# A change to a kernel

A Trainium2 kernel in Tile for eight cores. Each change is traced through the code before it is run; then its result is given, and at the end why.

## The inputs

From the reference program:

~~~python
kernel_name = 'mk_adaln_d1_jaxref_r8_edb1f9'
~~~

The reference program's inputs, by name, type and shape, before any split over the cores:

~~~text
L0_attn_x: bfloat16 [1, 2048, 256]
L0_attn_A_log: bfloat16 [256, 16]
L0_attn_D_param: bfloat16 [256]
L0_attn_x_proj_w: bfloat16 [160, 256]
L0_attn_dt_proj_w: bfloat16 [256, 128]
L0_attn_dt_proj_b: bfloat16 [256]
L0_ffn_gate_w: bfloat16 [704, 256]
L0_ffn_up_w: bfloat16 [704, 256]
L0_ffn_down_w: bfloat16 [256, 704]
L0_ffn_gate_s: bfloat16 [704]
L0_ffn_up_s: bfloat16 [704]
L0_ffn_down_s: bfloat16 [256]
L0_c: bfloat16 [1, 256]
L0_wmod: bfloat16 [256, 1536]
~~~

## The kernel

This version passes the check below.

~~~python
import numpy as np
import concourse.bass as bass
import concourse.tile as tile
from concourse import mybir
DT = mybir.dt
ALU = mybir.AluOpType
AF = mybir.ActivationFunctionType
AX = mybir.AxisListType
F32, BF = DT.float32, DT.bfloat16
NI = 704
IT = [(i * 128, 128) for i in range(5)] + [(640, 64)]
ALL = [list(range(8))]
def input_shard_spec():
    return {"L0_attn_x": (None, ("core_a", "core_b", "hbm"), None)}
def kernel(tc, ins, outs):
    nc = tc.nc
    V, S, P, T, Y = nc.vector, nc.scalar, nc.gpsimd, nc.tensor, nc.sync
    out = outs[0]
    x = ins["L0_attn_x"][0]
    mask_tab = nc.inline_tensor(np.tril(np.ones((8, 8), np.float32), -1), name="mask_tab")
    pid = nc.sync.partition_id()
    with tc.sbuf_pool(name="sb", bufs=1) as sb, tc.psum_pool(name="ps", bufs=1) as ps, \
            tc.tile_pool(name="dr", bufs=1, space=bass.MemoryType.DRAM) as dr:
        def t(shape, dt, name):
            return sb.tile(shape, dt, name=name)
        everyS = t([128, 8, 2], F32, "everyS")
        everyH = [t([128, 8, 16], F32, "everyH%d" % h) for h in range(2)]
        full = [t([128, 8, 256], BF, "full%d" % j) for j in range(2)]
        shared = [everyS[:], everyH[0][:], everyH[1][:], full[0][:], full[1][:]]
        eng = mybir.EngineType
        with tc.manual_schedule(engines={eng.PE, eng.DVE, eng.Activation, eng.Pool, eng.SP}):
            xt = t([128, 2, 256], BF, "xt")
            wmod = t([128, 2, 1536], BF, "wmod")
            ccol = t([128, 2], BF, "ccol")
            dtw = t([128, 2, 128], BF, "dtw")
            xpw = t([128, 256], BF, "xpw")
            bcw = t([32, 256], BF, "bcw")
            alog = t([128, 2, 16], BF, "alog")
            dtb = t([1, 256], BF, "dtb")
            dpar = t([128, 2], BF, "dpar")
            mask = t([128, 8], F32, "mask")
            sc = t([128, 2, 6], BF, "sc")
            dns = t([128, 2], BF, "dns")
            wn = {nm: t([128, 6, 256], BF, nm + "w") for nm in ("gate", "up")}
            dwn = t([128, 2, NI], BF, "dwn")
            ident = t([128, 128], BF, "ident")
            zeros = t([128, 512], BF, "zeros")
            ones = t([1, 256], BF, "ones")
            mhalf = t([128, 2], F32, "mhalf")
            dumi = t([1, 1], F32, "dumi")
            dumo = t([1, 8], F32, "dumo")
            apr = [t([128, 16, 128], F32, "apr%d" % h) for h in range(2)]
            hs = [t([128, 16, 128], BF, "hs%d" % h) for h in range(2)]
            E = [t([128, 16, 130], BF, "E%d" % h) for h in range(2)]
            wa = [t([128, 16, 128], BF, "wa%d" % h) for h in range(2)]
            qq = [t([128, 16, 128], BF, "qq%d" % h) for h in range(2)]
            ae = [t([128, 16, 128], BF, "ae%d" % h) for h in range(2)]
            G = [t([128, 16, 128], BF, "G%d" % h) for h in range(2)]
            ch = [[t([128, 16, 128], BF, "ch%d%d" % (h, j)) for j in range(2)] for h in range(2)]
            ec = [[t([128, 16, 128], BF, "ec%d%d" % (h, j)) for j in range(2)] for h in range(2)]
            sendH = [t([128, 16], F32, "sendH%d" % h) for h in range(2)]
            hc = [t([128, 16], F32, "hc%d" % h) for h in range(2)]
            hw = [t([128, 16, 8], F32, "hw%d" % h) for h in range(2)]
            dH = [t([128, 16, 128], BF, "dH%d" % h) for h in range(2)]
            W = t([128, 2, 16, 8], F32, "W")
            gT = {nm: t([128, 2, 768], BF, nm + "T") for nm in ("gate", "up")}
            py = [ps.tile([128, 256], F32, name="py%d" % j, tag="py%d" % j, bufs=1) for j in range(2)]
            def pa():
                return ps.tile([128, 512], F32, name="pa", tag="pa", bufs=3)
            def pb():
                return ps.tile([128, 512], F32, name="pb", tag="pb", bufs=2)
            def pm():
                return ps.tile([128, 512], F32, name="pm", tag="pm", bufs=1)
            def fl(ap):
                return ap.rearrange("p a b -> p (a b)")
            def diag(out_ap, col, n):
                P.affine_select(out=out_ap, in_=col.unsqueeze(2).to_broadcast([128, n, 128]), compare_op=ALU.is_equal,
                                fill=0.0, base=0, pattern=[[0, n], [-1, 128]], channel_multiplier=1)
            V.memset(sc[:], 0.0)
            wmv = ins["L0_wmod"].rearrange("(k p) n -> p k n", p=128)
            Y.dma_start(out=xt[:], in_=x.rearrange("(p two) d -> p two d", two=2))
            S.dma_start(out=dtw[:], in_=ins["L0_attn_dt_proj_w"].rearrange("(k p) r -> p k r", p=128))
            P.dma_start(out=alog[:], in_=ins["L0_attn_A_log"].rearrange("(k p) n -> p k n", p=128))
            Y.dma_start(out=ccol[:], in_=ins["L0_c"].rearrange("o (k p) -> p (o k)", p=128))
            Y.dma_start(out=xpw[:], in_=ins["L0_attn_x_proj_w"][0:128, :])
            Y.dma_start(out=wmod[:, :, 0:512], in_=wmv[:, :, 0:512])
            Y.dma_start(out=bcw[:], in_=ins["L0_attn_x_proj_w"][128:160, :])
            Y.dma_start(out=dtb[:], in_=ins["L0_attn_dt_proj_b"][:].unsqueeze(0))
            Y.dma_start(out=wmod[:, :, 512:1536], in_=wmv[:, :, 512:1536])
            Y.dma_start(out=dpar[:], in_=ins["L0_attn_D_param"].rearrange("(k p) -> p k", p=128))
            Y.dma_start(out=dns[:], in_=ins["L0_ffn_down_s"].rearrange("(k p) -> p k", p=128))
            for j, nm in enumerate(("gate_s", "up_s")):
                s_ = ins["L0_ffn_" + nm]
                Y.dma_start(out=sc[:, j, 0:5], in_=s_[0:640].rearrange("(a p) -> p a", p=128))
                Y.dma_start(out=sc[0:64, j, 5:6], in_=s_[640:704].rearrange("(p o) -> p o", o=1))
            Y.dma_start(out=mask[:], in_=mask_tab[bass.ds(pid, 1), :].to_broadcast([128, 8]))
            V.memset(ident[:], 0.0)
            V.memset(zeros[:], 0.0)
            V.memset(mhalf[:], -0.5)
            V.memset(dumi[:], 0.0)
            V.memset(ones[:], 1.0)
            S.activation(out=dumo[:, 0:1], in_=dumi[:], func=AF.Exp)
            P.affine_select(out=ident[:], in_=ident[:], compare_op=ALU.not_equal, fill=1.0, base=0,
                            pattern=[[-1, 128]], channel_multiplier=1)
            for h in range(2):
                P.memset(apr[h][:, :, 0:1], 0.0)
                P.memset(E[h][:, :, 0:1], 1.0)
                P.memset(ch[h][0][:, :, 0:1], 0.0)
            for nm in ("gate", "up"):
                P.memset(gT[nm][:, :, 704:768], 0.0)
            def warm(k):
                for _ in range(k):
                    p = pm()
                    T.matmul(p[:], zeros[:, 0:128], zeros[:], start=True, stop=True)
            for j in range(2):
                T.matmul(py[j][:], zeros[:, 0:128], zeros[:, 0:256], start=True, stop=False, skip_group_check=True)
            warm(3)
            st = t([128, 2, 6], F32, "st")
            mv = t([128, 2, 2], F32, "mv")
            ve = t([128, 2], F32, "ve")
            rs = t([128, 2], F32, "rs")
            xn = t([128, 2, 256], BF, "xn")
            sg = t([128, 2], F32, "sg")
            cs = t([128, 2], BF, "cs")
            mod = t([128, 6, 2], F32, "mod")
            Aexp = t([128, 2, 16], F32, "Aexp")
            An = t([128, 2, 16], BF, "An")
            dA = [t([128, 16, 128], BF, "dA%d" % h) for h in range(2)]
            def modul(lo, hi, c):
                p = pm()
                for m in range(lo, hi):
                    for h in range(2):
                        for k in range(2):
                            c0 = m * 256 + h * 128
                            T.matmul(p[:, m * 2 + h:m * 2 + h + 1], wmod[:, k, c0:c0 + 128], cs[:, k:k + 1],
                                     start=(k == 0), stop=(k == 1))
                V.tensor_copy(out=mod[:, lo:hi, :].rearrange("p a b -> p (a b)"), in_=p[:, lo * 2:hi * 2])
                V.tensor_scalar(out=mod[:, c, :], in0=mod[:, c, :], scalar1=1.0, scalar2=None, op0=ALU.add)
            for j in range(2):
                V.bn_stats(out=st[:, j, :], in_=xt[:, j, :])
            for j in range(2):
                V.bn_aggr(out=mv[:, j, :], in_=st[:, j, :])
            V.tensor_scalar(out=ve[:], in0=mv[:, :, 1], scalar1=1e-5, scalar2=None, op0=ALU.add)
            P.tensor_tensor(out=rs[:], in0=ve[:], in1=mhalf[:], op=ALU.pow)
            S.activation(out=sg[:], in_=ccol[:], func=AF.Exp, scale=-1.0)
            V.tensor_scalar(out=sg[:], in0=sg[:], scalar1=1.0, scalar2=None, op0=ALU.add)
            V.reciprocal(out=sg[:], in_=sg[:])
            V.tensor_tensor(out=cs[:], in0=sg[:], in1=ccol[:], op=ALU.mult)
            for j in range(2):
                V.tensor_scalar(out=xn[:, j, :], in0=xt[:, j, :], scalar1=mv[:, j, 0:1], scalar2=rs[:, j:j + 1],
                                op0=ALU.subtract, op1=ALU.mult)
            dtwT = t([128, 256], BF, "dtwT")
            pw = ps.tile([128, 2, 128], BF, name="pw", tag="pb", bufs=2)
            for k in range(2):
                T.transpose(pw[:, k, :], dtw[:, k, :], ident[:])
            S.copy(out=dtwT[:], in_=fl(pw[:]))
            warm(1)
            S.activation(out=Aexp[:], in_=alog[:], func=AF.Exp)
            V.tensor_scalar(out=An[:], in0=Aexp[:], scalar1=-1.0, scalar2=None, op0=ALU.mult)
            diag(dA[0][:], An[:, 0, :], 16)
            w2 = t([128, 2, 256], BF, "w2")
            pq = pb()
            for k in range(2):
                T.matmul(pq[:, k * 256:(k + 1) * 256], xpw[:, k * 128:(k + 1) * 128], dtwT[:], start=True, stop=True)
            S.copy(out=fl(w2[:]), in_=pq[:])
            S.activation(out=dumo[:, 1:2], in_=Aexp[0:1, 0, 0:1], func=AF.Softplus)
            warm(1)
            modul(0, 2, 1)
            wbc = t([128, 2, 32], BF, "wbc")
            pw2 = ps.tile([128, 2, 32], BF, name="pw2", tag="pb", bufs=2)
            for k in range(2):
                T.transpose(pw2[:, k, :], bcw[:, k * 128:(k + 1) * 128], ident[0:32, 0:32])
            px = ps.tile([128, 2, 256], BF, name="px", tag="pa", bufs=3)
            for j in range(2):
                for h in range(2):
                    T.transpose(px[:, h, j * 128:(j + 1) * 128], xn[:, j, h * 128:(h + 1) * 128], ident[:])
            pd = pb()
            for h in range(2):
                T.matmul(pd[:, h * 256:(h + 1) * 256], dtb[:, h * 128:(h + 1) * 128], ones[:], start=(h == 0), stop=False, skip_group_check=True)
            warm(1)
            hT = t([128, 2, 256], BF, "hT")
            V.tensor_scalar(out=hT[:, 0, :], in0=px[:, 0, :], scalar1=mod[:, 1, 0:1], scalar2=mod[:, 0, 0:1],
                            op0=ALU.mult, op1=ALU.add)
            V.tensor_scalar(out=hT[:, 1, :], in0=px[:, 1, :], scalar1=mod[:, 1, 1:2], scalar2=mod[:, 0, 1:2],
                            op0=ALU.mult, op1=ALU.add)
            V.tensor_copy(out=wbc[:], in_=pw2[:])
            pbt = pm()
            for j in range(2):
                for k in range(2):
                    T.matmul(pbt[:, j * 32:(j + 1) * 32], hT[:, k, j * 128:(j + 1) * 128], wbc[:, k, :],
                             start=(k == 0), stop=(k == 1))
            bct = t([128, 2, 32], BF, "bct")
            V.tensor_copy(out=fl(bct[:]), in_=pbt[:, 0:64])
            for k in range(2):
                for h in range(2):
                    T.matmul(pd[:, h * 256:(h + 1) * 256], w2[:, k, h * 128:(h + 1) * 128], hT[:, k, :], start=False, stop=(k == 1), skip_group_check=True)
            dl = t([128, 2, 256], BF, "dl")
            S.activation(out=fl(dl[:]), in_=pd[:], func=AF.Softplus)
            S.activation(out=dumo[:, 2:3], in_=dl[0:1, 0, 0:1], func=AF.Exp)
            pcc = pb()
            for k in range(2):
                T.matmul(pcc[0:16, 0:256], wbc[:, k, 16:32], hT[:, k, :], start=(k == 0), stop=(k == 1))
            cc16 = t([16, 256], BF, "cc16")
            M = [t([128, 16, 128], BF, "M%d" % j) for j in range(2)]
            for q in range(2):
                for j in (1, 0):
                    diag(M[j][:, q * 8:q * 8 + 8, :], bct[:, j, q * 8:q * 8 + 8], 8)
            dx = t([128, 2, 256], BF, "dx")
            dxt = t([128, 2, 256], BF, "dxt")
            dsum = t([128, 2, 128], BF, "dsum")
            Sb = t([128, 2, 128], BF, "Sb")
            sendS = t([128, 2], F32, "sendS")
            cbm = t([128, 16], F32, "cbm")
            cb = t([128, 1], F32, "cb")
            dcb = t([128, 128], BF, "dcb")
            dD = t([128, 2, 128], BF, "dD")
            gt = t([128, 2, 2], F32, "gt")
            gm = t([128, 2, 2], F32, "gm")
            dsf = t([128, 2], F32, "dsf")
            ddn = t([128, 2, 128], BF, "ddn")
            z = t([128, 2, 128], BF, "z")
            dga = t([128, 2, 128], BF, "dga")
            mga = t([128, 2, 8], F32, "mga")
            dpg = t([128, 2], F32, "dpg")
            dsc = t([128, 2, 6, 128], BF, "dsc")
            Sm = t([128, 2, 8], F32, "Sm")
            Sp = t([128, 2, 8], F32, "Sp")
            with tc.collective(replica_groups=ALL, shared_outs=shared, sems=5) as cc:
                def bcast(i, dst, srcap, acq):
                    cc.remote_dma_broadcast_einops(dst, srcap, remote_sem=cc.sems[i], repeat="R p f -> S p R f")
                    cc.wait_inc(cc.sems[i], 16, acquire=[acq])
                def A1(g):
                    h, ns = g // 4, slice((g % 4) * 4, (g % 4) * 4 + 4)
                    pe = pa()
                    T.matmul(pe[:], dl[:, h, 128:256], fl(dA[h][:, ns, :]), start=True, stop=True)
                    S.activation(out=fl(wa[h][:, ns, :]), in_=pe[:], func=AF.Exp)
                def A2(g):
                    h, ns = g // 4, slice((g % 4) * 4, (g % 4) * 4 + 4)
                    pe = pa()
                    for n in range(4):
                        T.matmul(pe[:, n * 128:(n + 1) * 128], dA[h][:, (g % 4) * 4 + n, :], dsum[:, h, :], start=True, stop=True)
                    S.activation(out=apr[h][:, ns, 1:128], in_=pe[:].rearrange("p (n k) -> p n k", n=4)[:, :, 1:128], func=AF.Exp)
                def Q(g):
                    h, ns = g // 4, slice((g % 4) * 4, (g % 4) * 4 + 4)
                    V.tensor_tensor(out=qq[h][:, ns, :], in0=wa[h][:, ns, :],
                                    in1=dxt[:, 0:1, h * 128:(h + 1) * 128].to_broadcast([128, 4, 128]), op=ALU.mult)
                pps = {}
                def PP(g):
                    h, ns = g // 4, slice((g % 4) * 4, (g % 4) * 4 + 4)
                    pp = pps[g] = pb()
                    T.matmul(pp[:], dxt[:, 1, h * 128:(h + 1) * 128], fl(M[1][:, ns, :]), start=True, stop=False, skip_group_check=True)
                    for n in range(4):
                        m = (g % 4) * 4 + n
                        T.matmul(pp[:, n * 128:(n + 1) * 128], qq[h][:, m, :], M[0][:, m, :], start=False, stop=(n == 3), skip_group_check=True)
                def SC(g):
                    h, ns = g // 4, slice((g % 4) * 4, (g % 4) * 4 + 4)
                    V.tensor_tensor_scan(out=fl(hs[h][:, ns, :]), data0=fl(apr[h][:, ns, :]), data1=pps[g][:],
                                         initial=0.0, op0=ALU.mult, op1=ALU.add)
                def P2(g):
                    h, ns = g // 4, slice((g % 4) * 4, (g % 4) * 4 + 4)
                    pe = pa()
                    for n in range(4):
                        T.matmul(pe[:, n * 128:(n + 1) * 128], dA[h][:, (g % 4) * 4 + n, :], dl[:, h, 0:128], start=True, stop=True)
                    S.activation(out=fl(ae[h][:, ns, :]), in_=pe[:], func=AF.Exp)
                    pe = pa()
                    for n in range(4):
                        T.matmul(pe[:, n * 128:(n + 1) * 128], dA[h][:, (g % 4) * 4 + n, :], Sb[:, h, :], start=True, stop=True)
                    S.activation(out=E[h][:, ns, 1:129], in_=pe[:].rearrange("p (n k) -> p n k", n=4), func=AF.Exp)
                def mul(e, o, a, b, n0, n1):
                    e.tensor_tensor(out=o[:, n0:n1, :], in0=a[:, n0:n1, :], in1=b[:, n0:n1, :], op=ALU.mult)
                CR = t([128, 16, 256], BF, "CR")
                Co, Ce = CR[:, :, 128:256], CR[:, :, 0:128]
                def mG(e, h, n0, n1):
                    mul(e, G[h], ae[h], Ce, n0, n1)
                def mEC(e, h, j, n0, n1):
                    if j:
                        mul(e, ec[h][1], E[h][:, :, 1:129], Co, n0, n1)
                    else:
                        mul(e, ec[h][0], E[h][:, :, 0:128], G[h], n0, n1)
                def mCH(e, h, j, n0, n1):
                    if j:
                        mul(e, ch[h][1], hs[h], Co, n0, n1)
                    else:
                        mul(e, ch[h][0][:, :, 1:128], hs[h][:, :, 0:127], G[h][:, :, 1:128], n0, n1)
                def carry(h):
                    V.tensor_tensor(out=hw[h][:], in0=W[:, h], in1=everyH[h][:].rearrange("p j n -> p n j"), op=ALU.mult)
                    V.tensor_reduce(out=hc[h][:], in_=hw[h][:], op=ALU.add, axis=AX.X)
                V.tensor_tensor(out=dx[:], in0=dl[:], in1=hT[:], op=ALU.mult)
                V.tensor_tensor(out=dsum[:], in0=dl[:, :, 0:128], in1=dl[:, :, 128:256], op=ALU.add)
                V.tensor_copy(out=cc16[:], in_=pcc[0:16, 0:256])
                for nm in ("gate", "up"):
                    Y.dma_start(out=wn[nm][:, 0:5, :], in_=ins["L0_ffn_%s_w" % nm][0:640, :].rearrange("(a p) d -> p a d", p=128))
                cdr = dr.tile([16, 256], BF, name="cdr")
                Y.dma_start(out=cdr[:], in_=cc16[:])
                Y.dma_start(out=CR[:], in_=cdr[:].unsqueeze(0).to_broadcast([128, 16, 256]))
                for nm in ("gate", "up"):
                    Y.dma_start(out=wn[nm][0:64, 5, :], in_=ins["L0_ffn_%s_w" % nm][640:704, :])
                Y.dma_start(out=dwn[:], in_=ins["L0_ffn_down_w"].rearrange("(k p) i -> p k i", p=128))
                A1(0)
                pdx = ps.tile([128, 2, 256], BF, name="pdx", tag="pm", bufs=1)
                for j in range(2):
                    for h in range(2):
                        T.transpose(pdx[:, j, h * 128:(h + 1) * 128], dx[:, h, j * 128:(j + 1) * 128], ident[:])
                V.tensor_copy(out=dxt[:], in_=pdx[:])
                A2(0)
                A1(1)
                A2(1)
                Q(0)
                V.tensor_tensor(out=cbm[:], in0=bct[:, 0, 0:16], in1=bct[:, 0, 16:32], op=ALU.mult)
                Q(1)
                V.tensor_reduce(out=cb[:], in_=cbm[:], op=ALU.add, axis=AX.X)
                A1(2)
                PP(0)
                SC(0)
                A2(2)
                PP(1)
                for h in range(2):
                    V.tensor_tensor_scan(out=Sb[:, h, :], data0=dsum[:, h, :], data1=zeros[:, 0:128], initial=0.0, op0=ALU.add, op1=ALU.add)
                V.tensor_copy(out=sendS[:], in_=Sb[:, :, 127])
                diag(dA[1][:], An[:, 1, :], 16)
                bcast(0, everyS[:], sendS[:], everyS[:])
                diag(dsc[:].rearrange("p a b c -> p (a b) c"), fl(sc[:]), 12)
                Q(2)
                SC(1)
                A1(3)
                A2(3)
                PP(2)
                modul(2, 6, 4)
                P2(0)
                Q(3)
                SC(2)
                V.tensor_scalar(out=gt[:], in0=mod[:].rearrange("p (a three) h -> p a three h", three=3)[:, :, 2, :], scalar1=0.0, scalar2=2.0,
                                op0=ALU.is_ge, op1=ALU.mult)
                V.scalar_tensor_tensor(out=gm[:], in0=mod[:].rearrange("p (a three) h -> p a three h", three=3)[:, :, 2, :], scalar=-1.0, in1=mod[:].rearrange("p (a three) h -> p a three h", three=3)[:, :, 2, :], op0=ALU.mult, op1=ALU.max)
                V.tensor_scalar(out=gm[:], in0=gm[:], scalar1=0.25, scalar2=None, op0=ALU.max)
                V.scalar_tensor_tensor(out=gt[:], in0=gt[:], scalar=-1.0, in1=gm[:], op0=ALU.add, op1=ALU.mult)
                PP(3)
                P2(1)
                A1(4)
                A2(4)
                V.tensor_tensor(out=dsf[:], in0=gt[:, 1, :], in1=dns[:], op=ALU.mult)
                V.tensor_tensor(out=dpg[:], in0=gt[:, 0, :], in1=dpar[:], op=ALU.mult)
                V.tensor_scalar(out=dcb[:], in0=ident[:], scalar1=cb[:], scalar2=None, op0=ALU.mult)
                V.tensor_tensor(out=Sm[:], in0=everyS[:].rearrange("p j h -> p h j"), in1=mask[:].unsqueeze(1).to_broadcast([128, 2, 8]), op=ALU.mult)
                for h in range(2):
                    V.tensor_scalar(out=mga[:, h, :], in0=mask[:], scalar1=gt[:, 0, h:h + 1], scalar2=None, op0=ALU.mult)
                    V.tensor_tensor_scan(out=Sp[:, h, :], data0=Sm[:, h, :], data1=zeros[:, 0:8], initial=0.0, op0=ALU.add, op1=ALU.add)
                SC(3)
                for h in range(2):
                    V.tensor_scalar(out=Sp[:, h, :], in0=Sp[:, h, :], scalar1=-1.0, scalar2=Sp[:, h, 7:8], op0=ALU.mult, op1=ALU.add)
                V.tensor_copy(out=sendH[0][:], in_=hs[0][:, :, 127])
                mG(P, 0, 0, 4)
                mG(P, 0, 4, 8)
                for h in range(2):
                    P.tensor_tensor(out=W[:, h], in0=An[:, h, :].unsqueeze(2).to_broadcast([128, 16, 8]),
                                    in1=Sp[:, h, :].unsqueeze(1).to_broadcast([128, 16, 8]), op=ALU.mult)
                bcast(1, everyH[0][:], sendH[0][:], everyH[0][:])
                P2(2)
                Q(4)
                PP(4)
                A1(5)
                A2(5)
                SC(4)
                mG(P, 0, 8, 12)
                diag(dga[:], gt[:, 0, :], 2)
                diag(dD[:], dpg[:], 2)
                diag(ddn[:], dsf[:], 2)
                P2(3)
                Q(5)
                PP(5)
                A1(6)
                A2(6)
                S.activation(out=W[:], in_=W[:], func=AF.Exp)
                for h in range(2):
                    P.tensor_tensor(out=W[:, h], in0=W[:, h], in1=mga[:, h:h + 1, :].to_broadcast([128, 16, 8]), op=ALU.mult)
                mG(P, 0, 12, 16)
                mEC(P, 0, 1, 0, 8)
                SC(5)
                pz = pm()
                for h in range(2):
                    T.matmul(pz[:, h * 128:(h + 1) * 128], dxt[:, 0, h * 128:(h + 1) * 128], dcb[:], start=True, stop=True)
                S.copy(out=fl(z[:]), in_=pz[:, 0:256])
                A1(7)
                Q(6)
                PP(6)
                A2(7)
                SC(6)
                P2(4)
                P2(5)
                Q(7)
                PP(7)
                carry(0)
                for j in range(2):
                    for h in range(2):
                        T.matmul(py[j][:, h * 128:(h + 1) * 128], hT[:, h, j * 128:(j + 1) * 128], dD[:, h, :], start=False, stop=False, skip_group_check=True)
                for h in range(2):
                    T.matmul(py[0][:, h * 128:(h + 1) * 128], z[:, h, :], dga[:, h, :], start=False, stop=False, skip_group_check=True)
                for j in range(2):
                    T.matmul(py[j][:], ident[:], xt[:, j, :], start=False, stop=False, skip_group_check=True)
                P2(6)
                P2(7)
                SC(7)
                V.tensor_copy(out=sendH[1][:], in_=hs[1][:, :, 127])
                bcast(2, everyH[1][:], sendH[1][:], everyH[1][:])
                diag(dH[0][:], hc[0][:], 16)
                mEC(P, 0, 1, 8, 16)
                def gprep(w_, nm, k):
                    for a, b in ((0, 4), (4, 6)):
                        pt = pa()
                        for it in range(a, b):
                            i0, isz = IT[it]
                            T.matmul(pt[:, i0 - a * 128:i0 - a * 128 + isz], wn[nm][0:isz, it, k * 128:(k + 1) * 128],
                                     dsc[0:isz, w_, it, 0:isz], start=True, stop=True)
                        e0 = min(b * 128, NI)
                        S.copy(out=gT[nm][:, k, a * 128:e0], in_=pt[:, 0:e0 - a * 128])
                dwT = t([128, 6, 256], BF, "dwT")
                def dprep(a):
                    pt = pa()
                    for it in range(a, a + 2):
                        i0, isz = IT[it]
                        for k in range(2):
                            c0 = (it - a) * 256 + k * 128
                            T.matmul(pt[0:isz, c0:c0 + 128], dwn[:, k, i0:i0 + isz], ddn[:, k, :], start=True, stop=True)
                    if a < 4:
                        S.copy(out=fl(dwT[:, a:a + 2, :]), in_=pt[:])
                    else:
                        S.copy(out=dwT[:, 4, :], in_=pt[:, 0:256])
                        S.copy(out=dwT[0:64, 5, :], in_=pt[0:64, 256:512])
                def ysum(h, j, a, rhs, last=False):
                    for n in range(16):
                        T.matmul(py[j][:, h * 128:(h + 1) * 128], a[:, n, :], rhs[:, h, :] if rhs is dga else rhs[:, n, :], start=False,
                                 stop=(last and n == 15), skip_group_check=True)
                mCH(V, 1, 1, 0, 16)
                gprep(0, "gate", 0)
                mCH(V, 0, 1, 0, 16)
                ysum(1, 1, ch[1][1], dga)
                gprep(0, "gate", 1)
                mEC(V, 1, 1, 0, 16)
                ysum(0, 1, ch[0][1], dga)
                gprep(1, "up", 0)
                mCH(V, 0, 0, 0, 16)
                ysum(0, 1, ec[0][1], dH[0])
                carry(1)
                diag(dH[1][:, 8:16, :], hc[1][:, 8:16], 8)
                for n in range(8):
                    if n < 4:
                        V.tensor_scalar(out=dH[1][:, n, :], in0=ident[:], scalar1=hc[1][:, n:n + 1], scalar2=None, op0=ALU.mult)
                    else:
                        S.activation(out=dH[1][:, n, :], in_=ident[:], func=AF.Copy, scale=hc[1][:, n:n + 1])
                mG(P, 1, 0, 4)
                mG(P, 1, 4, 8)
                ysum(1, 1, ec[1][1], dH[1], True)
                gprep(1, "up", 1)
                dprep(0)
                dprep(2)
                dprep(4)
                S.activation(out=dumo[:, 3:4], in_=E[1][0:1, 15, 100:101], func=AF.Silu)
                ysum(0, 0, ch[0][0], dga)
                x1 = t([128, 2, 256], F32, "x1")
                st2 = t([128, 2, 6], F32, "st2")
                mv2 = t([128, 2, 2], F32, "mv2")
                rs2 = t([128, 2], F32, "rs2")
                xn2 = t([128, 2, 256], BF, "xn2")
                h2 = [[t([128, 128], BF, "h2%d%d" % (j, h)) for h in range(2)] for j in range(2)]
                sil = t([128, 2, 6, 128], BF, "sil")
                hd = t([128, 2, 6, 128], BF, "hd")
                res = t([128, 2, 256], BF, "res")
                ov = out[0].rearrange("(r p two) d -> p r two d", r=8, two=2)
                def x1stat(j):
                    V.bn_stats(out=st2[:, j, :], in_=py[j][:])
                    V.bn_aggr(out=mv2[:, j, :], in_=st2[:, j, :])
                    V.tensor_scalar(out=rs2[:, j:j + 1], in0=mv2[:, j, 1:2], scalar1=1e-5, scalar2=None, op0=ALU.add)
                    P.tensor_tensor(out=rs2[:, j:j + 1], in0=rs2[:, j:j + 1], in1=mhalf[:, 0:1], op=ALU.pow)
                    S.copy(out=x1[:, j, :], in_=py[j][:])
                def xnorm(j):
                    V.tensor_scalar(out=xn2[:, j, :], in0=py[j][:], scalar1=mv2[:, j, 0:1], scalar2=rs2[:, j:j + 1],
                                    op0=ALU.subtract, op1=ALU.mult)
                    pt = ps.tile([128, 2, 128], BF, name="pt", tag="pb", bufs=2)
                    for h in range(2):
                        T.transpose(pt[:, h, :], xn2[:, j, h * 128:(h + 1) * 128], ident[:])
                    V.tensor_scalar(out=h2[j][0][:], in0=pt[:, 0, :], scalar1=mod[:, 4, 0:1], scalar2=mod[:, 3, 0:1],
                                    op0=ALU.mult, op1=ALU.add)
                    V.tensor_scalar(out=h2[j][1][:], in0=pt[:, 1, :], scalar1=mod[:, 4, 1:2], scalar2=mod[:, 3, 1:2],
                                    op0=ALU.mult, op1=ALU.add)
                pgs = {}
                def GU(j, a):
                    pg = pgs[j, a] = pa()
                    for g_, nm in enumerate(("gate", "up")):
                        for it in range(a, a + 2):
                            c0 = (g_ * 2 + it - a) * 128
                            for k in range(2):
                                T.matmul(pg[:, c0:c0 + 128], gT[nm][:, k, it * 128:(it + 1) * 128], h2[j][k][:], start=(k == 0), stop=(k == 1))
                    S.activation(out=fl(sil[:, j, a:a + 2, :]), in_=pg[:, 0:256], func=AF.Silu)
                def HD(j, a):
                    V.tensor_tensor(out=fl(hd[:, j, a:a + 2, :]), in0=fl(sil[:, j, a:a + 2, :]), in1=pgs[j, a][:, 256:512], op=ALU.mult)
                pos = {}
                def DN(j, a, b):
                    if a == 0:
                        pos[j] = pb()
                    for it in range(a, b):
                        isz = IT[it][1]
                        T.matmul(pos[j][:, 0:256], hd[0:isz, j, it, :], dwT[0:isz, it, :], start=(it == 0), stop=(it == 5))
                def FIN(j):
                    V.tensor_tensor(out=res[:, j, :], in0=pos[j][:, 0:256], in1=x1[:, j, :], op=ALU.add)
                    bcast(4 - j, full[j][:], res[:, j, :], full[j][:])
                    Y.dma_start(out=ov[:, :, j, :], in_=full[j][:])
                mEC(V, 0, 0, 0, 16)
                x1stat(1)
                mG(V, 1, 8, 16)
                ysum(0, 0, ec[0][0], dH[0])
                warm(2)
                xnorm(1)
                mCH(V, 1, 0, 0, 16)
                GU(1, 0)
                GU(1, 2)
                GU(1, 4)
                HD(1, 0)
                HD(1, 2)
                HD(1, 4)
                ysum(1, 0, ch[1][0], dga)
                mEC(V, 1, 0, 0, 16)
                DN(1, 0, 6)
                ysum(1, 0, ec[1][0], dH[1], True)
                x1stat(0)
                FIN(1)
                warm(3)
                xnorm(0)
                GU(0, 0)
                GU(0, 2)
                GU(0, 4)
                HD(0, 0)
                HD(0, 2)
                DN(0, 0, 4)
                HD(0, 4)
                DN(0, 4, 6)
                FIN(0)
~~~

## The check

Each version is built for the chip and then run in the instruction-level simulator with its race detector on. The run must end, and the outputs must be finite and agree with the reference within bounds. A version can fail by a data race, a semaphore race, a deadlock, NaN or inf, wrong values, a read of memory that it has not written, or a refusal by the build. The simulator fills memory that was never written with NaN and refuses most reads of bytes that still belong to an earlier tile. Tile gives a tile its slot at its first write; tiles of one tag take their slots in the order in which the code first writes them, while other ready work may be reordered; a deadlock over slots is found when the kernel is built.

## Change 1, to the kernel above

~~~diff
--- before.py
+++ after.py
@@ -127,13 +127,15 @@
             An = t([128, 2, 16], BF, "An")
             dA = [t([128, 16, 128], BF, "dA%d" % h) for h in range(2)]
             def modul(lo, hi, c):
-                p = pm()
+                p = pa()
                 for m in range(lo, hi):
                     for h in range(2):
                         for k in range(2):
                             c0 = m * 256 + h * 128
                             T.matmul(p[:, m * 2 + h:m * 2 + h + 1], wmod[:, k, c0:c0 + 128], cs[:, k:k + 1],
                                      start=(k == 0), stop=(k == 1))
+                return p
+            def modev(p, lo, hi, c):
                 V.tensor_copy(out=mod[:, lo:hi, :].rearrange("p a b -> p (a b)"), in_=p[:, lo * 2:hi * 2])
                 V.tensor_scalar(out=mod[:, c, :], in0=mod[:, c, :], scalar1=1.0, scalar2=None, op0=ALU.add)
             for j in range(2):
@@ -164,47 +166,11 @@
                 T.matmul(pq[:, k * 256:(k + 1) * 256], xpw[:, k * 128:(k + 1) * 128], dtwT[:], start=True, stop=True)
             S.copy(out=fl(w2[:]), in_=pq[:])
             S.activation(out=dumo[:, 1:2], in_=Aexp[0:1, 0, 0:1], func=AF.Softplus)
-            warm(1)
-            modul(0, 2, 1)
+            modev(modul(0, 2, 1), 0, 2, 1)
             wbc = t([128, 2, 32], BF, "wbc")
             pw2 = ps.tile([128, 2, 32], BF, name="pw2", tag="pb", bufs=2)
             for k in range(2):
                 T.transpose(pw2[:, k, :], bcw[:, k * 128:(k + 1) * 128], ident[0:32, 0:32])
-            px = ps.tile([128, 2, 256], BF, name="px", tag="pa", bufs=3)
-            for j in range(2):
-                for h in range(2):
-                    T.transpose(px[:, h, j * 128:(j + 1) * 128], xn[:, j, h * 128:(h + 1) * 128], ident[:])
-            pd = pb()
-            for h in range(2):
-                T.matmul(pd[:, h * 256:(h + 1) * 256], dtb[:, h * 128:(h + 1) * 128], ones[:], start=(h == 0), stop=False, skip_group_check=True)
-            warm(1)
-            hT = t([128, 2, 256], BF, "hT")
-            V.tensor_scalar(out=hT[:, 0, :], in0=px[:, 0, :], scalar1=mod[:, 1, 0:1], scalar2=mod[:, 0, 0:1],
-                            op0=ALU.mult, op1=ALU.add)
-            V.tensor_scalar(out=hT[:, 1, :], in0=px[:, 1, :], scalar1=mod[:, 1, 1:2], scalar2=mod[:, 0, 1:2],
-                            op0=ALU.mult, op1=ALU.add)
-            V.tensor_copy(out=wbc[:], in_=pw2[:])
-            pbt = pm()
-            for j in range(2):
-                for k in range(2):
-                    T.matmul(pbt[:, j * 32:(j + 1) * 32], hT[:, k, j * 128:(j + 1) * 128], wbc[:, k, :],
-                             start=(k == 0), stop=(k == 1))
-            bct = t([128, 2, 32], BF, "bct")
-            V.tensor_copy(out=fl(bct[:]), in_=pbt[:, 0:64])
-            for k in range(2):
-                for h in range(2):
-                    T.matmul(pd[:, h * 256:(h + 1) * 256], w2[:, k, h * 128:(h + 1) * 128], hT[:, k, :], start=False, stop=(k == 1), skip_group_check=True)
-            dl = t([128, 2, 256], BF, "dl")
-            S.activation(out=fl(dl[:]), in_=pd[:], func=AF.Softplus)
-            S.activation(out=dumo[:, 2:3], in_=dl[0:1, 0, 0:1], func=AF.Exp)
-            pcc = pb()
-            for k in range(2):
-                T.matmul(pcc[0:16, 0:256], wbc[:, k, 16:32], hT[:, k, :], start=(k == 0), stop=(k == 1))
-            cc16 = t([16, 256], BF, "cc16")
-            M = [t([128, 16, 128], BF, "M%d" % j) for j in range(2)]
-            for q in range(2):
-                for j in (1, 0):
-                    diag(M[j][:, q * 8:q * 8 + 8, :], bct[:, j, q * 8:q * 8 + 8], 8)
             dx = t([128, 2, 256], BF, "dx")
             dxt = t([128, 2, 256], BF, "dxt")
             dsum = t([128, 2, 128], BF, "dsum")
@@ -225,6 +191,47 @@
             dsc = t([128, 2, 6, 128], BF, "dsc")
             Sm = t([128, 2, 8], F32, "Sm")
             Sp = t([128, 2, 8], F32, "Sp")
+            px = ps.tile([128, 2, 256], BF, name="px", tag="pa", bufs=3)
+            for j in range(2):
+                for h in range(2):
+                    T.transpose(px[:, h, j * 128:(j + 1) * 128], xn[:, j, h * 128:(h + 1) * 128], ident[:])
+            pd = pb()
+            for h in range(2):
+                T.matmul(pd[:, h * 256:(h + 1) * 256], dtb[:, h * 128:(h + 1) * 128], ones[:], start=(h == 0), stop=False, skip_group_check=True)
+            pmo = modul(2, 6, 4)
+            hT = t([128, 2, 256], BF, "hT")
+            V.tensor_scalar(out=hT[:, 0, :], in0=px[:, 0, :], scalar1=mod[:, 1, 0:1], scalar2=mod[:, 0, 0:1],
+                            op0=ALU.mult, op1=ALU.add)
+            V.tensor_scalar(out=hT[:, 1, :], in0=px[:, 1, :], scalar1=mod[:, 1, 1:2], scalar2=mod[:, 0, 1:2],
+                            op0=ALU.mult, op1=ALU.add)
+            V.tensor_copy(out=wbc[:], in_=pw2[:])
+            pbt = pm()
+            for j in range(2):
+                for k in range(2):
+                    T.matmul(pbt[:, j * 32:(j + 1) * 32], hT[:, k, j * 128:(j + 1) * 128], wbc[:, k, :],
+                             start=(k == 0), stop=(k == 1))
+            bct = t([128, 2, 32], BF, "bct")
+            V.tensor_copy(out=fl(bct[:]), in_=pbt[:, 0:64])
+            modev(pmo, 2, 6, 4)
+            V.tensor_scalar(out=gt[:], in0=mod[:].rearrange("p (a three) h -> p a three h", three=3)[:, :, 2, :], scalar1=0.0, scalar2=2.0, op0=ALU.is_ge, op1=ALU.mult)
+            V.scalar_tensor_tensor(out=gm[:], in0=mod[:].rearrange("p (a three) h -> p a three h", three=3)[:, :, 2, :], scalar=-1.0, in1=mod[:].rearrange("p (a three) h -> p a three h", three=3)[:, :, 2, :], op0=ALU.mult, op1=ALU.max)
+            V.tensor_tensor(out=cbm[:], in0=bct[:, 0, 0:16], in1=bct[:, 0, 16:32], op=ALU.mult)
+            V.tensor_scalar(out=gm[:], in0=gm[:], scalar1=0.25, scalar2=None, op0=ALU.max)
+            V.tensor_reduce(out=cb[:], in_=cbm[:], op=ALU.add, axis=AX.X)
+            V.scalar_tensor_tensor(out=gt[:], in0=gt[:], scalar=-1.0, in1=gm[:], op0=ALU.add, op1=ALU.mult)
+            for k in range(2):
+                for h in range(2):
+                    T.matmul(pd[:, h * 256:(h + 1) * 256], w2[:, k, h * 128:(h + 1) * 128], hT[:, k, :], start=False, stop=(k == 1), skip_group_check=True)
+            dl = t([128, 2, 256], BF, "dl")
+            S.activation(out=fl(dl[:]), in_=pd[:], func=AF.Softplus)
+            S.activation(out=dumo[:, 2:3], in_=dl[0:1, 0, 0:1], func=AF.Exp)
+            pcc = pb()
+            for k in range(2):
+                T.matmul(pcc[0:16, 0:256], wbc[:, k, 16:32], hT[:, k, :], start=(k == 0), stop=(k == 1))
+            cc16 = t([16, 256], BF, "cc16")
+            M = [t([128, 16, 128], BF, "M%d" % j) for j in range(2)]
+            for q, j in ((0, 1), (0, 0), (1, 1)):
+                diag(M[j][:, q * 8:q * 8 + 8, :], bct[:, j, q * 8:q * 8 + 8], 8)
             with tc.collective(replica_groups=ALL, shared_outs=shared, sems=5) as cc:
                 def bcast(i, dst, srcap, acq):
                     cc.remote_dma_broadcast_einops(dst, srcap, remote_sem=cc.sems[i], repeat="R p f -> S p R f")
@@ -256,16 +263,17 @@
                     h, ns = g // 4, slice((g % 4) * 4, (g % 4) * 4 + 4)
                     V.tensor_tensor_scan(out=fl(hs[h][:, ns, :]), data0=fl(apr[h][:, ns, :]), data1=pps[g][:],
                                          initial=0.0, op0=ALU.mult, op1=ALU.add)
-                def P2(g):
-                    h, ns = g // 4, slice((g % 4) * 4, (g % 4) * 4 + 4)
+                def P2x(g, rhs, o):
                     pe = pa()
                     for n in range(4):
-                        T.matmul(pe[:, n * 128:(n + 1) * 128], dA[h][:, (g % 4) * 4 + n, :], dl[:, h, 0:128], start=True, stop=True)
-                    S.activation(out=fl(ae[h][:, ns, :]), in_=pe[:], func=AF.Exp)
-                    pe = pa()
-                    for n in range(4):
-                        T.matmul(pe[:, n * 128:(n + 1) * 128], dA[h][:, (g % 4) * 4 + n, :], Sb[:, h, :], start=True, stop=True)
-                    S.activation(out=E[h][:, ns, 1:129], in_=pe[:].rearrange("p (n k) -> p n k", n=4), func=AF.Exp)
+                        T.matmul(pe[:, n * 128:(n + 1) * 128], dA[g // 4][:, (g % 4) * 4 + n, :], rhs, start=True, stop=True)
+                    S.activation(out=o, in_=pe[:].rearrange("p (n k) -> p n k", n=4), func=AF.Exp)
+                def P2a(g):
+                    h, ns = g // 4, slice((g % 4) * 4, (g % 4) * 4 + 4)
+                    P2x(g, dl[:, h, 0:128], ae[h][:, ns, :])
+                def P2b(g):
+                    h, ns = g // 4, slice((g % 4) * 4, (g % 4) * 4 + 4)
+                    P2x(g, Sb[:, h, :], E[h][:, ns, 1:129])
                 def mul(e, o, a, b, n0, n1):
                     e.tensor_tensor(out=o[:, n0:n1, :], in0=a[:, n0:n1, :], in1=b[:, n0:n1, :], op=ALU.mult)
                 CR = t([128, 16, 256], BF, "CR")
@@ -285,8 +293,6 @@
                 def carry(h):
                     V.tensor_tensor(out=hw[h][:], in0=W[:, h], in1=everyH[h][:].rearrange("p j n -> p n j"), op=ALU.mult)
                     V.tensor_reduce(out=hc[h][:], in_=hw[h][:], op=ALU.add, axis=AX.X)
-                V.tensor_tensor(out=dx[:], in0=dl[:], in1=hT[:], op=ALU.mult)
-                V.tensor_tensor(out=dsum[:], in0=dl[:, :, 0:128], in1=dl[:, :, 128:256], op=ALU.add)
                 V.tensor_copy(out=cc16[:], in_=pcc[0:16, 0:256])
                 for nm in ("gate", "up"):
                     Y.dma_start(out=wn[nm][:, 0:5, :], in_=ins["L0_ffn_%s_w" % nm][0:640, :].rearrange("(a p) d -> p a d", p=128))
@@ -296,100 +302,112 @@
                 for nm in ("gate", "up"):
                     Y.dma_start(out=wn[nm][0:64, 5, :], in_=ins["L0_ffn_%s_w" % nm][640:704, :])
                 Y.dma_start(out=dwn[:], in_=ins["L0_ffn_down_w"].rearrange("(k p) i -> p k i", p=128))
+                V.tensor_tensor(out=dx[:], in0=dl[:], in1=hT[:], op=ALU.mult)
+                V.tensor_tensor(out=dsum[:], in0=dl[:, :, 0:128], in1=dl[:, :, 128:256], op=ALU.add)
+                def SB(h):
+                    V.tensor_tensor_scan(out=Sb[:, h, :], data0=dsum[:, h, :], data1=zeros[:, 0:128], initial=0.0, op0=ALU.add, op1=ALU.add)
+                SB(0)
                 A1(0)
                 pdx = ps.tile([128, 2, 256], BF, name="pdx", tag="pm", bufs=1)
                 for j in range(2):
                     for h in range(2):
                         T.transpose(pdx[:, j, h * 128:(h + 1) * 128], dx[:, h, j * 128:(j + 1) * 128], ident[:])
                 V.tensor_copy(out=dxt[:], in_=pdx[:])
+                SB(1)
+                V.tensor_copy(out=sendS[:], in_=Sb[:, :, 127])
+                bcast(0, everyS[:], sendS[:], everyS[:])
+                diag(M[0][:, 8:16, :], bct[:, 0, 8:16], 8)
+                diag(dA[1][:], An[:, 1, :], 16)
+                diag(dsc[:].rearrange("p a b c -> p (a b) c"), fl(sc[:]), 12)
                 A2(0)
                 A1(1)
                 A2(1)
+                A1(2)
                 Q(0)
-                V.tensor_tensor(out=cbm[:], in0=bct[:, 0, 0:16], in1=bct[:, 0, 16:32], op=ALU.mult)
-                Q(1)
-                V.tensor_reduce(out=cb[:], in_=cbm[:], op=ALU.add, axis=AX.X)
-                A1(2)
-                PP(0)
-                SC(0)
-                A2(2)
-                PP(1)
-                for h in range(2):
-                    V.tensor_tensor_scan(out=Sb[:, h, :], data0=dsum[:, h, :], data1=zeros[:, 0:128], initial=0.0, op0=ALU.add, op1=ALU.add)
-                V.tensor_copy(out=sendS[:], in_=Sb[:, :, 127])
-                diag(dA[1][:], An[:, 1, :], 16)
-                bcast(0, everyS[:], sendS[:], everyS[:])
-                diag(dsc[:].rearrange("p a b c -> p (a b) c"), fl(sc[:]), 12)
-                Q(2)
-                SC(1)
-                A1(3)
-                A2(3)
-                PP(2)
-                modul(2, 6, 4)
-                P2(0)
-                Q(3)
-                SC(2)
-                V.tensor_scalar(out=gt[:], in0=mod[:].rearrange("p (a three) h -> p a three h", three=3)[:, :, 2, :], scalar1=0.0, scalar2=2.0,
-                                op0=ALU.is_ge, op1=ALU.mult)
-                V.scalar_tensor_tensor(out=gm[:], in0=mod[:].rearrange("p (a three) h -> p a three h", three=3)[:, :, 2, :], scalar=-1.0, in1=mod[:].rearrange("p (a three) h -> p a three h", three=3)[:, :, 2, :], op0=ALU.mult, op1=ALU.max)
-                V.tensor_scalar(out=gm[:], in0=gm[:], scalar1=0.25, scalar2=None, op0=ALU.max)
-                V.scalar_tensor_tensor(out=gt[:], in0=gt[:], scalar=-1.0, in1=gm[:], op0=ALU.add, op1=ALU.mult)
-                PP(3)
-                P2(1)
-                A1(4)
-                A2(4)
                 V.tensor_tensor(out=dsf[:], in0=gt[:, 1, :], in1=dns[:], op=ALU.mult)
                 V.tensor_tensor(out=dpg[:], in0=gt[:, 0, :], in1=dpar[:], op=ALU.mult)
                 V.tensor_scalar(out=dcb[:], in0=ident[:], scalar1=cb[:], scalar2=None, op0=ALU.mult)
-                V.tensor_tensor(out=Sm[:], in0=everyS[:].rearrange("p j h -> p h j"), in1=mask[:].unsqueeze(1).to_broadcast([128, 2, 8]), op=ALU.mult)
-                for h in range(2):
-                    V.tensor_scalar(out=mga[:, h, :], in0=mask[:], scalar1=gt[:, 0, h:h + 1], scalar2=None, op0=ALU.mult)
-                    V.tensor_tensor_scan(out=Sp[:, h, :], data0=Sm[:, h, :], data1=zeros[:, 0:8], initial=0.0, op0=ALU.add, op1=ALU.add)
-                SC(3)
-                for h in range(2):
-                    V.tensor_scalar(out=Sp[:, h, :], in0=Sp[:, h, :], scalar1=-1.0, scalar2=Sp[:, h, 7:8], op0=ALU.mult, op1=ALU.add)
-                V.tensor_copy(out=sendH[0][:], in_=hs[0][:, :, 127])
-                mG(P, 0, 0, 4)
-                mG(P, 0, 4, 8)
-                for h in range(2):
-                    P.tensor_tensor(out=W[:, h], in0=An[:, h, :].unsqueeze(2).to_broadcast([128, 16, 8]),
-                                    in1=Sp[:, h, :].unsqueeze(1).to_broadcast([128, 16, 8]), op=ALU.mult)
-                bcast(1, everyH[0][:], sendH[0][:], everyH[0][:])
-                P2(2)
-                Q(4)
-                PP(4)
-                A1(5)
-                A2(5)
-                SC(4)
-                mG(P, 0, 8, 12)
                 diag(dga[:], gt[:, 0, :], 2)
                 diag(dD[:], dpg[:], 2)
                 diag(ddn[:], dsf[:], 2)
-                P2(3)
+                Q(1)
+                PP(0)
+                A2(2)
+                A1(3)
+                SC(0)
+                PP(1)
+                A2(3)
+                Q(2)
+                SC(1)
+                P2a(0)
+                P2b(0)
+                PP(2)
+                A1(4)
+                A2(4)
+                Q(3)
+                SC(2)
+                P2a(1)
+                PP(3)
+                P2b(1)
+                V.tensor_tensor(out=Sm[:], in0=everyS[:].rearrange("p j h -> p h j"), in1=mask[:].unsqueeze(1).to_broadcast([128, 2, 8]), op=ALU.mult)
+                for h in range(2):
+                    V.tensor_scalar(out=mga[:, h, :], in0=mask[:], scalar1=gt[:, 0, h:h + 1], scalar2=None, op0=ALU.mult)
+                    V.tensor_tensor_scan(out=Sp[:, h, :], data0=Sm[:, h, :], data1=zeros[:, 0:8], initial=0.0, op0=ALU.add, op1=ALU.add)
+                Q(4)
+                for h in range(2):
+                    V.tensor_scalar(out=Sp[:, h, :], in0=Sp[:, h, :], scalar1=-1.0, scalar2=Sp[:, h, 7:8], op0=ALU.mult, op1=ALU.add)
+                for h in range(2):
+                    P.tensor_tensor(out=W[:, h], in0=An[:, h, :].unsqueeze(2).to_broadcast([128, 16, 8]),
+                                    in1=Sp[:, h, :].unsqueeze(1).to_broadcast([128, 16, 8]), op=ALU.mult)
+                mG(P, 0, 0, 4)
+                SC(3)
+                V.tensor_copy(out=sendH[0][:], in_=hs[0][:, :, 127])
+                bcast(1, everyH[0][:], sendH[0][:], everyH[0][:])
+                mG(P, 0, 4, 8)
+                A1(5)
+                A2(5)
+                PP(4)
+                P2a(2)
+                P2b(2)
+                S.activation(out=W[:], in_=W[:], func=AF.Exp)
+                for h in range(2):
+                    P.tensor_tensor(out=W[:, h], in0=W[:, h], in1=mga[:, h:h + 1, :].to_broadcast([128, 16, 8]), op=ALU.mult)
+                mG(P, 0, 8, 12)
                 Q(5)
+                SC(4)
+                A1(6)
                 PP(5)
-                A1(6)
                 A2(6)
-                S.activation(out=W[:], in_=W[:], func=AF.Exp)
-                for h in range(2):
-                    P.tensor_tensor(out=W[:, h], in0=W[:, h], in1=mga[:, h:h + 1, :].to_broadcast([128, 16, 8]), op=ALU.mult)
+                P2a(3)
+                P2b(3)
                 mG(P, 0, 12, 16)
                 mEC(P, 0, 1, 0, 8)
+                Q(6)
                 SC(5)
-                pz = pm()
-                for h in range(2):
-                    T.matmul(pz[:, h * 128:(h + 1) * 128], dxt[:, 0, h * 128:(h + 1) * 128], dcb[:], start=True, stop=True)
-                S.copy(out=fl(z[:]), in_=pz[:, 0:256])
+                PP(6)
                 A1(7)
-                Q(6)
-                PP(6)
                 A2(7)
+                P2a(4)
+                P2b(4)
+                Q(7)
                 SC(6)
-                P2(4)
-                P2(5)
-                Q(7)
                 PP(7)
                 carry(0)
+                SC(7)
+                V.tensor_copy(out=sendH[1][:], in_=hs[1][:, :, 127])
+                diag(dH[0][:], hc[0][:], 16)
+                bcast(2, everyH[1][:], sendH[1][:], everyH[1][:])
+                mEC(P, 0, 1, 8, 16)
+                pz = pm()
+                for h in range(2):
+                    T.matmul(pz[:, h * 128:(h + 1) * 128], dxt[:, 0, h * 128:(h + 1) * 128], dcb[:], start=True, stop=True)
+                P2a(5)
+                P2b(5)
+                P2a(6)
+                P2b(6)
+                S.copy(out=fl(z[:]), in_=pz[:, 0:256])
+                P2a(7)
+                P2b(7)
                 for j in range(2):
                     for h in range(2):
                         T.matmul(py[j][:, h * 128:(h + 1) * 128], hT[:, h, j * 128:(j + 1) * 128], dD[:, h, :], start=False, stop=False, skip_group_check=True)
@@ -397,13 +415,6 @@
                     T.matmul(py[0][:, h * 128:(h + 1) * 128], z[:, h, :], dga[:, h, :], start=False, stop=False, skip_group_check=True)
                 for j in range(2):
                     T.matmul(py[j][:], ident[:], xt[:, j, :], start=False, stop=False, skip_group_check=True)
-                P2(6)
-                P2(7)
-                SC(7)
-                V.tensor_copy(out=sendH[1][:], in_=hs[1][:, :, 127])
-                bcast(2, everyH[1][:], sendH[1][:], everyH[1][:])
-                diag(dH[0][:], hc[0][:], 16)
-                mEC(P, 0, 1, 8, 16)
                 def gprep(w_, nm, k):
                     for a, b in ((0, 4), (4, 6)):
                         pt = pa()
~~~

### Trace

1. Hunks in order.
- `modul` takes its tile from `pa` (tag "pa", 3 slots) instead of `pm`, and returns it. The copy to `mod` and the +1 move to `modev`.
- One `warm(1)` goes. `modev(modul(0, 2, 1), 0, 2, 1)` takes its place. The block from `px` to `M` moves below the small tile declarations.
- The moved block gains `pmo = modul(2, 6, 4)`, its `modev`, the `gt`/`gm` chain, and `cbm`/`cb`. The `M` loop drops (1, 0).
- `P2` splits into `P2x`, `P2a`, `P2b`.
- `dx` and `dsum` follow the DMA block. `SB(h)` replaces the pair of scans, and `bcast(0)` comes earlier. `M[0][:, 8:16]`, `dA[1]` and `dsc` follow it.
- The loops over g are reordered. `pz`, `z`, `P2a(5..7)` and `P2b(5..7)` come after `bcast(2)`, and the `py` additions after them.

2. Can the order deadlock? With `tc.manual_schedule` over all five engines, each queue follows the code. A cycle needs an instruction that waits for something later in the code, either a slot or a producer. So each tag is counted.

Tag pa, 3 slots: #0 is `modul(0,2)`, #1 `px`, #2 `pmo`, #3 A1(0), #4 A2(0), #5 A1(1), #6 A2(1), #7 A1(2).
- #3 needs #0 freed; its only reader is in `modev(..., 0, 2, 1)`, written earlier.
- #4 needs `px` freed; the two `hT` operations precede it.
- #5 needs `pmo` freed. `modev(pmo, 2, 6, 4)` stands after `bct`, before the collective, so it is earlier too.
- From #3 on, every tile is read by the activation inside the same helper, so each release precedes the claim three tiles later. Middle trip: P2a(2), P2b(2), A1(6) each carry their own `S.activation`. Last trip: P2a(7), P2b(7), then `gprep`, whose copies are local.

3. Tag pb, 2 slots: `pw`, `pq`, `pw2`, `pd`, `pcc`, PP(0) to PP(7).
- `pd` needs `pq` freed, by the copy to `w2`.
- `pcc` needs `pw2` freed. `V.tensor_copy(out=wbc[:], in_=pw2[:])` is before it.
- PP(0) needs `pd` freed, by the Softplus to `dl`. PP(1) needs `pcc` freed, by the `cc16` copy.
- PP(2) needs SC(0); the text runs `SC(0)`, `PP(1)`, `A2(3)`, `Q(2)`, `SC(1)`, ..., `PP(2)`.
- PP(3) needs SC(1), earlier. PP(4) needs SC(2), before P2a(1). PP(5) needs SC(3), before `bcast(1)`. PP(6) needs SC(4). PP(7) needs SC(5), which stands just before PP(6).
- The later `pt` in `xnorm` needs SC(6) and `pos` needs SC(7); both are earlier.

No claim on this tag precedes its release.

4. Tag pm, 1 slot: the warm tiles have no readers. Then come `pbt` (read into `bct`), `pdx` (read into `dxt`) and `pz`. The copy of `pz` into `z` now stands four `P2x` calls after its matmuls. Does any pm claim fall in between? P2a(5) to P2b(6) use pa only, and the next pm claim is `warm(2)` near the end. The gap is harmless.

5. Is any producer now later than its reader? A DVE or PE read ahead of its write would be a read of memory that it has not written. By g:
- Q(g) needs A1(g) and `dxt`. A1(0), A1(1), A1(2) precede Q(0), and `dxt` is copied before that. A1(3) precedes Q(3), A1(4) precedes Q(4), A1(5) and A1(6) stand before Q(5) and Q(6), A1(7) before Q(7).
- PP(g) needs Q(g): PP(0) follows Q(1), PP(4) follows Q(4), PP(7) follows Q(7).
- SC(g) needs A2(g) and PP(g): SC(0) has A2(0) and PP(0); SC(3) has A2(3) and PP(3); SC(7) has A2(7) and PP(7). Column 0 of `apr` is still set by the memset.

Every trip has its writer first.

6. `M[0][:, 8:16, :]` left the loop. First reader: PP(2), with m = 8..11. The new `diag(M[0][:, 8:16, :], bct[:, 0, 8:16], 8)` is right after `bcast(0)`, well before. PP(0) and PP(1) read `M` columns 0..7, written by (0,1) and (0,0). `dA[1]` is first read by A1(4), after its diag. The same bytes are written under the same names.

7. `P2a`/`P2b` against Pool. `mG(P, 0, 0, 4)` needs `ae[0]` 0..3 from P2a(0), earlier. `mG(P, 0, 4, 8)` needs P2a(1), earlier; 8..12 needs P2a(2), which stands above it; 12..16 needs P2a(3), above it. `mEC(P, 0, 1, 0, 8)` reads `E[0]` 0..7 from P2b(0) and P2b(1); the second half reads P2b(2) and P2b(3). All eight of each call are present. Shape in `P2x`: input [128, 4, 128]; outputs `ae[h][:, ns, :]` and `E[h][:, ns, 1:129]`, both [128, 4, 128]. `Sb[:, h, :]` is written by SB(0) and SB(1) before P2b(0).

8. The `mod` chain. `modul(2, 6, 4)` writes columns 4 to 11: m = 2, h = 0 gives 4, and m = 5, h = 1 gives 11. `modev` reads `p[:, 4:12]`. Each column is a start at k = 0 and an accumulation at k = 1 before the next start, so clearing the bits of the bank loses nothing. The group open in `pd` meanwhile: does `pmo` clear its bits? `pd` holds a pb slot and `pmo` a pa slot, so they are different banks, and the Trainium skill's PSUM page limits the clear to one bank. `gt` and `gm` read `mod` indices 2 and 5 after `modev(pmo, ...)`. The final `gt` precedes `dsf`, `dpg`, `mga` and `dga`. `cb` is reduced before `dcb`.

9. Cross-core waits. The data that `bcast(0)` sends come from local `dl`. `Sm` waits for `everyS`, then Sp, W and Pool's `mG`, and then `bcast(1)`. Could a core wait for a peer that waits for it? Each core issues its broadcast 0 before anything that needs `everyS`; broadcast 1 precedes `carry(0)`, its first reader; broadcast 2 follows `diag(dH[0]...)`, which needs only broadcast 1. Rounds 0, 1, 2 keep their order and each has its own `cc.sems[i]`, so no other increment meets a wait. Which engine holds the wait is not printed, but any placement at the call sits after that round's send. `W` is written by Pool, passed through `AF.Exp`, multiplied by `mga`, and read in `carry(0)`, in that order; Tile derives these dependencies.

10. Operands. The moved DVE operations have at most one PSUM tensor, and Pool's inputs are all SBUF. No new SBUF tile appears; banks remain 3 + 2 + 1 + 2 = 8. `py` additions use `z`, `dga`, `dD`, all written before them, and `py` was started by the zero matmuls at the top, so the sums keep their terms.

11. Weighing. No fault was found. The riskiest new access is the held `pmo` tile in the 3-slot pa ring, closed by `modev(pmo, 2, 6, 4)` standing before A1(1). What remains is the unprinted placement of collective waits. The forecast is a pass.

Verdict before the run: it passes the check (chance of passing: 90 in 100).

### Result

The version passed the check.

## Why change 1 passed

A near version deadlocked:

~~~text
concourse.bass_interp.DeadlockException: Deadlock detected!
Tile pm_313 (needed by I-314, InstMatmult from kernel.py::211) is waiting for a slot of tag 'pm' (without tag= or offset=, a tile's tag is its name) of pool 'ps' (bufs=1); all of that tag's slots are held by pm_292.
If the tiles on a line above must be live at the same time, raise bufs= for their tag or give some of them another tag.
Core 0, ins I-315, InstMatmult from kernel.py::211 deadlocked waiting for instruction I-314, InstMatmult from kernel.py::211 to start in instruction I-315
[cut]
~~~

From that version to this one:

~~~diff
--- before.py
+++ after.py
@@ -128,5 +128,5 @@
             dA = [t([128, 16, 128], BF, "dA%d" % h) for h in range(2)]
             def modul(lo, hi, c):
-                p = pm()
+                p = pa()
                 for m in range(lo, hi):
                     for h in range(2):
~~~

The easiest break is the `pmo` tile, because `pmo = modul(2, 6, 4)` is filled early and read late. Between the two stand `pbt = pm()`, its matmuls and the `bct` copy; only then comes `modev(pmo, 2, 6, 4)`.

The near version differs only in `p = pm()` inside `modul`. There `pmo` and `pbt` share tag "pm", which has bufs=1. The `pbt` matmuls then need the slot that `pmo` holds. Its release waits for the `modev` copy on the Vector queue, behind the copy into `bct`, which needs the `pbt` matmuls: a cycle. The message shows this form: `pm_313` waits while `pm_292` holds the only slot. The message names neither in the code's words, but by the hunk headers line 211 is the `pbt` matmul, so `pm_313` is `pbt`. Then `pm_292` is `pmo`: of the "pm" tiles claimed before `pbt`, only `pmo` still awaits a read that is written after `pbt`.

Here `p = pa()` puts `pmo` in a tag of 3 slots, after `modul(0, 2, 1)` and `px`. `pbt` then meets only the warm-up tiles. The slot of `pmo` is wanted again by `A1(1)`, after `modev(pmo, 2, 6, 4)`. The original kernel kept `modul(2, 6, 4)` whole, with its reads inside, so one slot sufficed.

The rule comes from the code's `bufs` and the message: on queues kept in code order, the read that releases a tile must not stand behind work that needs the tile claiming its slot again.

On a chip. No chip run of this version is shown, and a pass in the simulator leaves that open.

The trace in hindsight. The forecast was right. Step 2 decided it: the tile `pmo` is freed by `modev` before `A1(1)`; step 4 shows "pm" without it, but never says what `pm()` would have done.

Step 1 is false: "One `warm(1)` goes" should be two, the second being replaced by `pmo = modul(2, 6, 4)`. Step 2 is false: "From #3 on, every tile is read by the activation inside the same helper". `GU` keeps its tile in `pgs` and `HD` reads columns 256 to 512 later; the three tiles of `GU(1, ...)` fill exactly 3 slots, and their `HD` calls precede `GU(0, 0)`.

Step 9 is false in saying that `diag(dH[0]...)` "needs only broadcast 1": `carry(0)` also reads `W`, which is built from `everyS`, so broadcast 0 is needed too. That does no harm, because each core sends broadcast 0 before it uses `everyS`. Step 9 also rested on a guess about the wait: by default `cc.wait_inc` executes nothing and holds later uses of the acquired buffers. The pass settles slots and order in the simulator.

To carry over. When a helper's PSUM read is split from its matmuls, list every claim of that tag between the two, and check that the tag's `bufs` covers all tiles live at once, given what each engine's queue puts before the releasing read.
